# A change to a kernel

A Trainium2 kernel in raw Bass. Each change is traced through the code before it is run; then its result is given, and at the end why.

## The inputs

From the reference program:

~~~python
kernel_name = 'mk_adaln_d1_jaxref_r8_cde214'
_drawn_inputs = setup_inputs
def setup_inputs(seed: int=0):
    np.random.seed(seed)
    _w = jnp.asarray
    def _L0_attn_setup():
        import math
        import jax, jax.numpy as jnp
        import numpy as np
        N_HEADS = 16
        D_EMBED = 128
        key = jax.random.key(seed)
        ks = jax.random.split(key, 5)
        b, l, d = (2, 256, D_EMBED)
        return {'x': jax.random.normal(ks[0], (b, l, d), dtype=jnp.float32), 'w_in': jax.random.normal(ks[1], (3 * d, d), dtype=jnp.float32) * 0.02, 'b_in': jax.random.normal(ks[2], (3 * d,), dtype=jnp.float32) * 0.02, 'w_out': jax.random.normal(ks[3], (d, d), dtype=jnp.float32) * 0.02, 'b_out': jax.random.normal(ks[4], (d,), dtype=jnp.float32) * 0.02}
    _L0_attn_in = _L0_attn_setup()
    def _L0_ffn_setup():
        import jax, jax.numpy as jnp
        import numpy as np
        B, S, D, E, F = (2, 256, 128, 14, 256)
        key = jax.random.key(seed)
        k = jax.random.split(key, 4)
        h = jax.random.normal(k[0], (B, S, D), dtype=jnp.float32)
        router_w = jax.random.normal(k[1], (D, E), dtype=jnp.float32) * 0.02
        w1 = jax.random.uniform(k[2], (E, D, F), dtype=jnp.float32, minval=-1.0, maxval=1.0) * float(np.sqrt(6.0 / D))
        w2 = jax.random.uniform(k[3], (E, F, D), dtype=jnp.float32, minval=-1.0, maxval=1.0) * float(np.sqrt(6.0 / F))
        b1 = jnp.zeros((E, F), dtype=jnp.float32)
        b2 = jnp.zeros((E, D), dtype=jnp.float32)
        return {'h': h, 'router_w': router_w, 'w1': w1, 'b1': b1, 'w2': w2, 'b2': b2}
    _L0_ffn_in = _L0_ffn_setup()
    _L0_c = _w((lambda *s: np.random.randn(*s).astype(np.float32) * 0.05)(32, 128))
    _L0_wmod = _w((lambda *s: np.random.randn(*s).astype(np.float32) * 0.05)(128, 6 * 128) * 128 ** (-0.5))
    _d = {'L0_attn_x': _L0_attn_in['x'], 'L0_attn_w_in': _L0_attn_in['w_in'], 'L0_attn_b_in': _L0_attn_in['b_in'], 'L0_attn_w_out': _L0_attn_in['w_out'], 'L0_attn_b_out': _L0_attn_in['b_out'], 'L0_ffn_router_w': _L0_ffn_in['router_w'], 'L0_ffn_w1': _L0_ffn_in['w1'], 'L0_ffn_b1': _L0_ffn_in['b1'], 'L0_ffn_w2': _L0_ffn_in['w2'], 'L0_ffn_b2': _L0_ffn_in['b2'], 'L0_c': _L0_c, 'L0_wmod': _L0_wmod}
    _x0 = _d['L0_attn_x']
    _d['L0_attn_x'] = jax.random.normal(jax.random.fold_in(jax.random.key(seed), 1), (32, 256, 128), dtype=_x0.dtype)
    del _x0
    return _d
def setup_inputs(seed=0):
    import zlib
    import numpy as np
    out = dict(_drawn_inputs(seed))
    spreads = {'L0_ffn_b1': (0.0, 2.0), 'L0_ffn_b2': (0.0, 2.0)}
    factors = {'L0_attn_w_in': 4.175, 'L0_attn_b_in': 8.0, 'L0_attn_w_out': 4.152, 'L0_attn_b_out': 8.0}
    for name, (base, spread) in spreads.items():
        noise = np.random.default_rng([zlib.crc32(name.encode()), seed]).standard_normal(out[name].shape)
        drawn = base * np.exp(spread * noise) if base else spread * noise
        out[name] = jnp.asarray(drawn.astype(out[name].dtype))
    for name, factor in factors.items():
        out[name] = (out[name] * factor).astype(out[name].dtype)
    return out
~~~

## The kernel

This version passes the check below. Parts that the changes do not touch are left out, as marked.

~~~python
from contextlib import ExitStack
import concourse.bass as bass
from concourse import mybir
from concourse.alu_op_type import AluOpType as ALU
F32 = mybir.dt.float32
BF16 = mybir.dt.bfloat16
I32 = mybir.dt.int32
ACT = mybir.ActivationFunctionType
AX_X = mybir.AxisListType.X
ds = bass.ds
P = 128
D = 128
B = 32
L = 256
LT = L // P
T = B * LT
NTOK = B * L
H = 16
DH = D // H
E = 14
F = 256
FH = F // P
SCALE = float(DH) ** -0.5
EPS = 1e-5
PAIRS = 8
RING = 3
HALF = H // 2
assert PAIRS * 4 == LT * H
Q_PART = [0, 1, 2, 0, 1, 0]
K_PART = [0, 0, 0, 1, 1, 2]
COMBOS = len(Q_PART)
ROWS = 8
ROOM = NTOK + P
PAD_AT = E * ROOM
H2, X2, GW, ID = 0, D, 2 * D, 3 * D
ROW = 3 * D + 1
NO_TOKEN = float(1 << 20)
SLOTS = 16
NT = T + E - 1
TURNS = NT // SLOTS
AT_W1, AT_W2, AT_OUT = 2, 4, 5
BUFS = 4
W1X = F + FH
X_LATE = 12
X_CHUNKS = [(0, 1), (1, 2), (2, 4), (4, 8)] + [(8 + 2 * n, 10 + 2 * n) for n in range(X_LATE)]
MODROWS = 5
MOD_GA, MOD_BIAS, MOD_SCALE, MOD_SHIFT, MOD_GB = range(MODROWS)
def need(eng, sem, value):
    if isinstance(value, int) and value <= 0:
        return
    eng.wait_ge(sem, value)
class Steps:
    def __init__(self, eng, sem, held):
        self.eng, self.sem, self.held, self.n = eng, sem, held, 0
    def then(self, ins):
        self.after(self.did(ins))
    def did(self, ins):
        self.n += 1
        ins.then_inc(self.sem, 1)
        return self.n
    def after(self, n, plain=False):
        self.eng.wait_ge(self.sem, n)
        if plain:
            self.plain()
    def plain(self):
        self.eng.sem_inc(self.held, 1)
class Batch:
    def __init__(self, n):
        self.n = n
    def there(self):
        return 0 <= self.n < B
    def ago(self, j):
        return Batch(self.n - j)
    def slot(self, ring):
        return self.n % ring
    def earlier(self, ring):
        return self.n // ring
    def done(self, ahead=0):
        return min(self.n + 1 + ahead, B)
RING_MOD = 6
PADS_AT = {0: range(0, 5), 1: range(5, 10), 2: range(10, E + 1)}
def over_batches(iteration, drain):
    for k in range(B):
        iteration(Batch(k))
    drain()
def in_range(j):
    return not isinstance(j, int) or 0 <= j < NT
def over_tiles(eng, step, lag):
    for s in range(SLOTS):
        step(s, s, 0)
    with eng.Fori(0, TURNS - 1) as i:
        for s in range(SLOTS):
            step(SLOTS * i + SLOTS + s, s, i + 1)
    for j in range(TURNS * SLOTS, NT + lag):
        step(j, j % SLOTS, j // SLOTS)
def build_adaln_attention_moe(nc, x, w_qkv, b_qk, b_v, w_out, b_out, router_w, w1x, w2, b2, c_t, wmod,
                              ident, before, expert_row, first_row, tile_numbers, token_numbers, out):
    with ExitStack() as ctx:
        def sb(name, shape, dt=F32):
            return ctx.enter_context(nc.sbuf_tensor(name, shape, dt))
        def ps(name, shape, dt=F32):
            return ctx.enter_context(nc.psum_tensor(name, shape, dt))
        def sem(name):
            return ctx.enter_context(nc.semaphore(name))
        def dram(name, shape, dt=F32):
            return nc.dram_tensor(name, shape, dt, kind="Internal").ap()
# ... lines 107 to 116 left out
        w_qk_s = sb("w_qk_s", [P, 2, D])
        b_qk_s = sb("b_qk_s", [P, 2, 2])
# ... lines 119 to 140 left out
        x_s = sb("x_s", [P, T, D])
# ... lines 142 to 146 left out
        mv = sb("mv", [P, 2, LT, 2])
        rstd = sb("rstd", [P, 2, 2 * LT])
        xhat1 = [sb(f"xhat1_{p}", [P, LT, D]) for p in range(2)]
        centred1 = sb("centred1", [P, LT, D])
        xhat2 = sb("xhat2", [P, LT, D])
        h_t = [sb(f"h_t{r}", [P, L]) for r in range(RING_MOD)]
        qk = sb("qk", [P, 2, L])
        rest = sb("rest", [P, 2, L])
        parts = sb("parts", [P, 2, 2, 3, L], BF16)
# ... lines 156 to 169 left out
        first = sb("first", [P, LT, E])
# ... lines 171 to 196 left out
        out_s = [out_room[:, s, :] for s in range(SLOTS)]
        scores = ps("scores", [P, RING, 1024])
        side_a = ps("side_a", [P, 512])
        side_b = ps("side_b", [P, 512])
        xhat_p = side_a[:, 0:L]
        att_p = side_a[:, 0:L]
        v_p = side_a[:, L:2 * L]
        x2_p = side_a[:, 0:L]
        h2_turn = side_b[:, 0:L]
        logit_p = side_b[:, L:L + LT * E]
        rank_p = side_b[:, L + 32:L + 32 + (LT + 1) * E]
        total_p = side_b[:, L + 32 + LT * E:L + 32 + (LT + 1) * E]
        hidden = [scores[:, 0, m * 512:m * 512 + F] for m in range(2)]
        expert_out = [scores[:, 1, m * 512:m * 512 + D] for m in range(2)]
        map_out = [side_a[0:1, n * NT:n * NT + NT] for n in range(2)]
        turned = [scores[:, 2, m * 512:m * 512 + P] for m in range(2)]
        c_loaded = sem("c_loaded")
        wmod_loaded = sem("wmod_loaded")
        w_qk_loaded = sem("w_qk_loaded")
        w_in_loaded = sem("w_in_loaded")
        stacks_set = sem("stacks_set")
        wmod_late_loaded = sem("wmod_late_loaded")
        first_q_ready = sem("first_q_ready")
        first_k_stored = sem("first_k_stored")
        b_qk_turned = sem("b_qk_turned")
        b_taken = sem("b_taken")
        w_moe_loaded = sem("w_moe_loaded")
        x_loaded = [sem(f"x_loaded{n}") for n in range(len(X_CHUNKS))]
        consts_set = sem("consts_set")
        exp_c = sem("exp_c")
        silu_done = sem("silu_done")
        weights_scaled = sem("weights_scaled")
        mod_done = sem("mod_done")
        mod_taken = sem("mod_taken")
        mod_ready = sem("mod_ready")
# ... lines 232 to 241 left out
        rstd_ready = sem("rstd_ready")
        centred = sem("centred")
        xhat1_ready = sem("xhat1_ready")
        xhat1_turned = sem("xhat1_turned")
        h_ready = sem("h_ready")
        q_done = sem("q_done")
        qk_done = sem("qk_done")
        qk_ready = sem("qk_ready")
        parts_ready = sem("parts_ready")
# ... lines 251 to 284 left out
        x_t_ready = sem("x_t_ready")
        w1_ready = sem("w1_ready")
        hid_done = sem("hid_done")
        hid_ready = sem("hid_ready")
        y_done = sem("y_done")
        y_biased = sem("y_biased")
        y_gated = sem("y_gated")
        out_ready = sem("out_ready")
        out_stored = [sem(f"out_stored{s}") for s in range(SLOTS)]
        LOADS_IN = 9
        SETS = 5
        LOADS_STACK = 2 * COMBOS
        LOADS_QK = 3
        LOADS_MOE = 3 * E // 2
        block = ctx.enter_context(nc.Block())
        def load_many(eng, row, at, n, low, high):
            return nc.values_load_multi_w_load_instructions(
                row[0:1, ds(at, n)], (eng.engine,), min_val=low, max_val=high,
                skip_runtime_bounds_check_because="counts and experts are bounded by the shapes")[1]
        def split_by(eng, steps, b):
            eng.wait_ge(qk_ready, b.done())
            need(eng, parts_stored, 16 * b.n - 16)
            if b.n == 2:
                eng.wait_ge(first_k_stored, 16)
            p = b.slot(2)
            steps.plain()
            steps.then(eng.tensor_copy(parts[:, p, :, 0, :], qk[:, :, :]))
            steps.then(eng.tensor_tensor(rest[:, :, :], qk[:, :, :], parts[:, p, :, 0, :], ALU.subtract))
            steps.plain()
            steps.then(eng.tensor_copy(parts[:, p, :, 1, :], rest[:, :, :]))
            eng.tensor_tensor(parts[:, p, :, 2, :], rest[:, :, :], parts[:, p, :, 1, :], ALU.subtract).then_inc(parts_ready, 1)
        def split_first(eng, steps, side, done):
            eng.wait_ge(qk_ready, 1)
            steps.plain()
            steps.then(eng.tensor_copy(parts[:, 0, side, 0, :], qk[:, side, :]))
            steps.then(eng.tensor_tensor(rest[:, side, :], qk[:, side, :], parts[:, 0, side, 0, :], ALU.subtract))
            steps.plain()
            steps.then(eng.tensor_copy(parts[:, 0, side, 1, :], rest[:, side, :]))
            eng.tensor_tensor(parts[:, 0, side, 2, :], rest[:, side, :], parts[:, 0, side, 1, :], ALU.subtract).then_inc(done, 1)
        def load_stacks_by(eng, p, sides):
            for side in sides:
                to, part_of = ((q_stack, Q_PART), (k_stack, K_PART))[side]
                for n, part in enumerate(part_of):
                    src = parts_dram[p, side, part].rearrange("(c g) t -> c (g t)", g=HALF)
                    eng.dma_start(to[p][n:P:ROWS, :, :].rearrange("c g t -> c (g t)"), src).then_inc(stacked[p], 16)
        @block.sync
        def _(sp):
            steps = Steps(sp, sp_held, sp_held)
            sp.dma_start(c_s[:, :], c_t).then_inc(c_loaded, 16)
            def load_x(n):
                t = slice(LT * X_CHUNKS[n][0], LT * X_CHUNKS[n][1])
                sp.dma_start(x_s[:, t, :], x_tiles[:, t, :]).then_inc(x_loaded[n], 16)
            load_x(0)
            sp.dma_start(w_qkv_s[:, :, :], w_qkv).then_inc(w_qk_loaded, 16)
            load_x(1)
            sp.dma_start(w_out_s[:, :], w_out).then_inc(w_in_loaded, 16)
# ... lines 341 to 343 left out
            def store_parts(b):
                p = b.slot(2)
                sp.wait_ge(parts_ready, b.done())
                sp.dma_start(parts_dram[p].rearrange("q s r t -> r (q s) t"),
                             parts[:, p].rearrange("r q s t -> r (q s) t")).then_inc(parts_stored, 16)
                sp.wait_ge(parts_stored, 16 * b.n + 16)
                steps.plain()
            sp.wait_ge(pad_set, 2)
            sp.wait_ge(stacks_set, 4)
            sp.wait_ge(first_q_ready, 1)
            sp.dma_start(parts_dram[0, 0].rearrange("s r t -> r s t"), parts[:, 0, 0]).then_inc(parts_stored, 16)
            sp.wait_ge(parts_stored, 16)
            steps.plain()
            load_stacks_by(sp, 0, (0,))
            load_x(3)
            store_parts(Batch(1))
            sp.wait_ge(mod_ready, 1)
            sp.dma_start(mod_rows, rows_out[:, :, :].rearrange("b r d -> b (r d)")).then_inc(mod_stored, 16)
            load_stacks_by(sp, 1, (0, 1))
            sp.wait_ge(mod_stored, 16)
            def load_late(b):
                if b.n < X_LATE:
                    load_x(len(X_CHUNKS) - X_LATE + b.n)
                k, kind = divmod(b.n - X_LATE, 2)
                if 0 <= k < E // 2:
                    e = slice(2 * k, 2 * k + 2)
                    if kind == 0:
                        sp.dma_start(w1x_s[:, e, :], w1x[:, e, :]).then_inc(w_moe_loaded, 16)
                        sp.dma_start(b2_s[:, e, :], b2[:, 2 * k * D:(2 * k + 2) * D].broadcast_to([P, 2 * D])).then_inc(w_moe_loaded, 16)
                    else:
                        sp.dma_start(w2_s[:, e, :, :], w2[:, e, :, :]).then_inc(w_moe_loaded, 16)
            def pad_front(b):
                for e in PADS_AT.get(b.n, ()):
                    sp.dma_start(table[ROOM * e:ROOM * e + P, :], pad_tile[:, :]).then_inc(pad_stored, 16)
            def iteration(b):
                load_late(b)
                r = b.slot(RING_MOD)
                sp.dma_start(mod_b[r][:, :, :], mod_rows[ds(b.n, 1), :].broadcast_to([P, MODROWS * D])).then_inc(mod_b_loaded[r], 16)
                if b.ago(-2).there():
                    store_parts(b.ago(-2))
                    sp.wait_ge(scored, PAIRS * b.n + PAIRS)
                    load_stacks_by(sp, b.slot(2), (0, 1))
                pad_front(b)
# ... lines 387 to 390 left out
            def load(j, s, turn):
                if s == 0:
                    rows_of_turn[:] = load_many(sp, tile_row, SLOTS * turn, SLOTS, 0, PAD_AT)
                need(sp, out_stored[s], 16 * turn)
                sp.dma_start(rows_in[s][:, :], table[ds(rows_of_turn[s], P), :]).then_inc(rows_loaded[s], 16)
# ... lines 396 to 398 left out
                sp.wait_ge(out_stored[s], 16 * len(range(s, NT, SLOTS)))
        @block.gpsimd
        def _(pool):
            steps = Steps(pool, pool_steps, pool_held)
            pool.memset(ones_s[:, :], 1.0).then_inc(consts_set, 1)
            pool.memset(minus_half[:, :], -0.5).then_inc(consts_set, 1)
            pool.memset(eps_s[:, :], EPS).then_inc(consts_set, 1)
            pool.memset(one_hot[:, :, :], 0.0).then_inc(consts_set, 1)
            pool.memset(batch_s[:, :], L).then_inc(consts_set, 1)
            pool.memset(pad_tile[:, 0:ID], 0.0).then_inc(pad_set, 1)
            pool.memset(pad_tile[:, ID:ROW].bitcast(I32), int(NO_TOKEN)).then_inc(pad_set, 1)
            for stack in (q_stack[1], k_stack[1]):
                pool.memset(stack[:, :, :], 0.0).then_inc(stacks_set, 1)
            pool.wait_ge(consts_set, SETS)
            def mod_row(b, r):
                return mod_b[b.slot(RING_MOD)][:, r:r + 1, :].broadcast_to([P, LT, D])
            def root(count):
                pool.wait_ge(stats, count)
                var = mv[:, :, :, 1:2].rearrange("p k t o -> p (k t o)")
                steps.then(pool.tensor_tensor(rstd[:, 0, :], var, eps_s[:, :], ALU.add))
                pool.tensor_tensor(rstd[:, 1, :], rstd[:, 0, :], minus_half[:, :], ALU.pow).then_inc(rstd_ready, 1)
            def normalise_x(b):
                x_b = x_s[:, ds(LT * b.n, LT), :]
                pool.tensor_tensor(centred1[:, :, :], x_b, mv[:, 0, :, 0:1].broadcast_to([P, LT, D]), ALU.subtract).then_inc(centred, 1)
                pool.wait_ge(rstd_ready, b.n + 1)
                pool.wait_ge(centred, b.done())
                root_of = rstd[:, 1, 0:LT].rearrange("p (t o) -> p t o", o=1).broadcast_to([P, LT, D])
                pool.tensor_tensor(xhat1[b.slot(2)][:, :, :], centred1[:, :, :], root_of, ALU.mult).then_inc(xhat1_ready, 1)
            def attention_rows(b):
                pool.wait_ge(inverted, b.done())
                need(pool, att_turned, b.n)
                def each_head(v):
                    return v.rearrange("p (n o) -> p n o", o=1).broadcast_to([P, LT * H, DH])
                pool.tensor_tensor(att[:, :, :].rearrange("p t (h d) -> p (t h) d", d=DH), each_head(exp_sum[:, b.slot(2), :]),
                                   each_head(inverse[:, :]), ALU.mult).then_inc(att_ready, 1)
            def gate(b):
                pool.wait_ge(mod_b_loaded[b.slot(RING_MOD)], 16 * b.earlier(RING_MOD) + 16)
                need(pool, projected, b.n)
                pool.tensor_tensor(w_gated[:, :], w_out_s[:, :], mod_b[b.slot(RING_MOD)][:, MOD_GA, :], ALU.mult).then_inc(gated, 1)
            def add_bias(b):
                x_b = x_s[:, ds(LT * b.n, LT), :]
                pool.tensor_tensor(x_b, x_b, mod_row(b, MOD_BIAS), ALU.add).then_inc(biased, 1)
            def modulate2(b):
                pool.wait_ge(xhat2_ready, b.done())
                steps.then(pool.tensor_tensor(h_scaled[:, :, :], xhat2[:, :, :], mod_row(b, MOD_SCALE), ALU.mult))
                pool.tensor_tensor(rows[b.slot(3)][:, :, H2:H2 + D], h_scaled[:, :, :], mod_row(b, MOD_SHIFT),
                                   ALU.add).then_inc(h2_ready, 1)
            def scatter(b):
                pool.wait_ge(weighed, b.done())
                r = b.slot(3)
                pool.tensor_tensor(rows[r][:, :, ID:ROW].bitcast(I32), token_id[:, :].rearrange("p (t o) -> p t o", o=1),
                                   batch_s[:, :].rearrange("p (t o) -> p t o", o=1), ALU.add)
                steps.then(pool.tensor_tensor(token_id[:, :], token_id[:, :], batch_s[:, :], ALU.add))
                pool.tensor_tensor(rows[r][:, :, GW:GW + D], mod_row(b, MOD_GB),
                                   weight[:, 1, :].rearrange("p (t o) -> p t o", o=1).broadcast_to([P, LT, D]),
                                   ALU.mult).then_inc(weighted, 1)
                if b.n == 0:
                    pool.wait_ge(pad_stored, 16 * (E + 1))
                pool.wait_ge(placed, b.done())
                pool.wait_ge(weighted, b.done())
                steps.plain()
                for t in range(LT):
                    pool.indirect_dma_start(table, bass.IndirectOffsetOnAxis(ap=place_i[r][:, t:t + 1], axis=0),
                                            rows[r][:, t, :], None).then_inc(scattered[r], 16)
            for n in range(2):
                root(n + 1)
                normalise_x(Batch(n))
            split_first(pool, steps, 1, parts_ready)
            root(3)
            normalise_x(Batch(2))
            split_by(pool, steps, Batch(1))
            pool.wait_ge(w_in_loaded, 16 * LOADS_IN)
            def iteration(b):
                root(b.n + 4)
                if b.ago(1).there():
                    attention_rows(b.ago(1))
                if b.ago(2).there():
                    modulate2(b.ago(2))
                if b.ago(1).there():
                    gate(b.ago(1))
# ... lines 479 to 486 left out
            def drain():
                last = Batch(B - 1)
                root(B + 4)
                modulate2(last.ago(1))
                attention_rows(last)
                gate(last)
                add_bias(last)
                scatter(last.ago(2))
                root(B + 5)
                scatter(last.ago(1))
                scatter(last)
            over_batches(iteration, drain)
            def store(j, s, turn):
                pool.wait_ge(out_ready, j + 1)
                steps.plain()
                pool.indirect_dma_start(out_rows, bass.IndirectOffsetOnAxis(ap=rows_in[s][:, ID:ROW].bitcast(I32), axis=0),
                                        out_s[s][:, :], None, bounds_check=NTOK - 1, oob_is_err=False).then_inc(out_stored[s], 16)
            over_tiles(pool, store, 0)
        @block.scalar
        def _(act):
            act.dma_start(wmod_s[:, 0:2 * D], wmod[:, 0:2 * D]).then_inc(wmod_loaded, 16)
            act.dma_start(ident_s[:, :], ident).then_inc(w_qk_loaded, 16)
            act.wait_ge(c_loaded, 16)
            act.activation(silu_s[:, 0, :], c_s[:, :], ACT.Exp, scale=-1.0).then_inc(exp_c, 1)
            act.dma_start(b_qk_s[:, 0, :], b_qk).then_inc(w_qk_loaded, 16)
            act.dma_start(wmod_s[:, 2 * D:6 * D], wmod[:, 2 * D:6 * D]).then_inc(wmod_late_loaded, 16)
            def exp_pair(b, i):
                act.wait_ge(maxed, PAIRS * b.n + i + 1)
                p, buf = b.slot(2), scores[:, (PAIRS * b.n + i) % RING, :]
                t, g = i // 4, i % 4 * 2
                for k in range(4):
                    n = t * H + k // 2 * HALF + g + k % 2
                    last = act.activation(buf[:, k * L:k * L + L], buf[:, k * L:k * L + L], ACT.Exp,
                                          bias=neg_max[:, p, n:n + 1], accum_out=exp_sum[:, p, n:n + 1])
                last.then_inc(exped, 1)
            def take_att(b):
                act.wait_ge(att_turned, b.done())
                need(act, opt_t_ready, b.n)
                act.copy(att_t[:, :], att_p).then_inc(att_t_ready, 1)
            def router_exp(b):
                act.wait_ge(below_ready, b.done())
                act.activation(exp_l[:, :, :], below[:, :, :], ACT.Exp).then_inc(expl_ready, 1)
            def iteration(b):
                for i in range(PAIRS):
                    exp_pair(b, i)
                    if i == 0 and b.ago(3).there():
                        router_exp(b.ago(3))
                    if i == 4 and b.ago(1).there():
                        take_att(b.ago(1))
            def drain():
                last = Batch(B - 1)
                router_exp(last.ago(2))
                take_att(last)
                router_exp(last.ago(1))
                router_exp(last)
                act.wait_ge(expl_ready, B)
                act.activation(gelu_first[:, :], exp_l[:, 0, 0:2], ACT.Gelu)
            act.dma_start(b_v_s[:, :], b_v.rearrange("o d -> d o")).then_inc(w_in_loaded, 16)
            act.dma_start(before_f[:, :], before).then_inc(w_in_loaded, 16)
            act.dma_start(expert_s[:, :, :], expert_row.broadcast_to([P, 3 * E])).then_inc(w_in_loaded, 16)
            act.dma_start(tile_no[:, :], tile_numbers).then_inc(w_in_loaded, 16)
            act.dma_start(token_id[:, :], token_numbers).then_inc(w_in_loaded, 16)
            act.dma_start(next_row[:, :], first_row.broadcast_to([P, E])).then_inc(w_in_loaded, 16)
            act.wait_ge(stacks_set, 4)
            act.wait_ge(parts_ready, 1)
            act.dma_start(parts_dram[0, 1].rearrange("s r t -> r s t"), parts[:, 0, 1]).then_inc(first_k_stored, 16)
            act.wait_ge(first_k_stored, 16)
            load_stacks_by(act, 0, (1,))
            over_batches(iteration, drain)
            def gelu(j, s, turn):
                if in_range(j):
                    act.wait_ge(x_turned, j + 1)
                    need(act, hid_done, j - BUFS + 1)
                    act.copy(x_t[:, s % BUFS, :], turned[s % 2]).then_inc(x_t_ready, 1)
                if in_range(j - AT_W1):
                    n, k = j - AT_W1, (s - AT_W1) % SLOTS
# ... lines 563 to 570 left out
        def _(pe):
# ... lines 572 to 576 left out
            last.then_inc(mod_done, 1)
            def late_mod():
                pe.wait_ge(wmod_late_loaded, 16)
                for n in range(2):
                    last = pe.matmul(scores[0:B, 0, n * 512:n * 512 + 3 * D], silu, wmod_s[:, n * 3 * D:(n + 1) * 3 * D], start=True, stop=True)
                last.then_inc(mod_done, 1)
            def turn_x(b):
                pe.wait_ge(xhat1_ready, b.done())
                need(pe, h_ready, b.n)
                need(pe, x2_ready, b.n - 3)
                for t in range(LT):
                    last = pe.transpose(xhat_p[:, t * P:t * P + P], xhat1[b.slot(2)][:, t, :], ident_s[:, :])
                last.then_inc(xhat1_turned, 1)
            def project_q(b):
                pe.wait_ge(h_ready, b.done())
                need(pe, qk_ready, b.n)
                need(pe, counted, b.n - 4)
                pe.matmul(side_b[:, 0:L], w_qk_s[:, 0, :], h_t[b.slot(RING_MOD)][:, :], start=True, stop=True)
            def project_k(b):
                pe.matmul(side_b[:, L:2 * L], w_qk_s[:, 1, :], h_t[b.slot(RING_MOD)][:, :], start=True, stop=True).then_inc(qk_done, 1)
            def score(b, i):
                p, c = b.slot(2), (PAIRS * b.n + i) % RING
                if i == 0:
                    pe.wait_ge(stacked[p], 16 * LOADS_STACK * b.earlier(2) + 16 * LOADS_STACK)
                need(pe, exped, PAIRS * b.n + i - RING + 1)
                t, g = i // 4, i % 4 * 2
                for j in range(2):
                    for e in range(2):
                        r = slice(64 * e, 64 * e + 64)
                        at = e * 512 + j * L
                        last = pe.matmul(scores[:, c, at:at + L], q_stack[p][r, g + j, t * P:t * P + P],
                                         k_stack[p][r, g + j, :], start=True, stop=True)
                last.then_inc(scored, 1)
            def turn_att(b):
                pe.wait_ge(att_ready, b.done())
                pe.wait_ge(h_ready, b.done(3))
                if not b.ago(-3).there():
                    need(pe, x2_ready, b.n)
                for t in range(LT):
                    last = pe.transpose(att_p[:, t * P:t * P + P], att[:, t, :], ident_s[:, :])
                last.then_inc(att_turned, 1)
            def project_v(b):
                pe.wait_ge(att_t_ready, b.done())
                pe.matmul(v_p, w_qkv_s[:, 2, :], h_t[b.slot(RING_MOD)][:, :], start=True, stop=True).then_inc(v_done, 1)
            def project_out(b):
                pe.wait_ge(opt_t_ready, b.done())
                pe.wait_ge(gated, b.done())
                for t in range(LT):
                    last = pe.matmul(x2_p[:, t * P:t * P + P], opt_t[:, t * P:t * P + P], w_gated[:, :], start=True, stop=True)
                last.then_inc(projected, 1)
            def turn_h2(b):
                pe.wait_ge(h2_ready, b.done())
                pe.wait_ge(qk_ready, b.done(4))
                if not b.ago(-4).there():
                    need(pe, counted, b.n)
                for t in range(LT):
                    last = pe.transpose(h2_turn[:, t * P:t * P + P], rows[b.slot(3)][:, t, H2:H2 + D], ident_s[:, :])
                last.then_inc(h2_turned, 1)
            def route(b):
                pe.wait_ge(h2_t_ready, b.done())
                for t in range(LT):
                    last = pe.matmul(logit_p[:, t * E:t * E + E], h2_t[:, t * P:t * P + P], router_s[:, :], start=True, stop=True)
                last.then_inc(logits_done, 1)
            def rank(b):
                pe.wait_ge(hot_ready, b.done())
                hot = one_hot[:, :, :].rearrange("p t e -> p (t e)")
                pe.matmul(rank_p, before_s[:, :], hot, start=True, stop=False, skip_group_check=True)
                pe.matmul(rank_p[:, E:3 * E], ones_s[:, :], hot[:, 0:2 * E], start=False, stop=False, skip_group_check=True)
                pe.matmul(total_p, ones_s[:, :], hot[:, 0:E], start=False, stop=True, skip_group_check=True).then_inc(ranked, 1)
            pe.wait_ge(weights_scaled, 3)
            pe.matmul(scores[:, 2, 0:2], ident_qk[:, :], b_qk_s[:, 0, :], start=True, stop=True).then_inc(b_qk_turned, 1)
            for n in range(2):
                turn_x(Batch(n))
                project_q(Batch(n))
                project_k(Batch(n))
                if n == 0:
                    late_mod()
            pe.wait_ge(b_taken, 1)
            pe.wait_ge(mod_taken, 2)
            pe.wait_ge(w_in_loaded, 16 * LOADS_IN)
            def iteration(b):
                score(b, 0)
                if b.ago(2).there():
                    project_out(b.ago(2))
                score(b, 1)
                if b.ago(3).there():
                    rank(b.ago(3))
                score(b, 2)
                if b.ago(-2).there():
# ... lines 666 to 730 left out
        def _(dve):
            steps = Steps(dve, dve_steps, dve_held)
            dve.memset(mv[:, :, :, :], 1.0)
            for stack in (q_stack[0], k_stack[0]):
                dve.memset(stack[:, :, :], 0.0).then_inc(stacks_set, 1)
            dve.wait_ge(exp_c, 1)
            steps.then(dve.tensor_scalar(silu_s[:, 0, :], silu_s[:, 0, :], 1.0, None, ALU.add))
            steps.then(dve.reciprocal(silu_s[:, 1, :], silu_s[:, 0, :]))
            dve.tensor_tensor(silu_s[:, 2, :], c_s[:, :], silu_s[:, 1, :], ALU.mult).then_inc(silu_done, 1)
            step = {}
            def sums_of_rows(src, bn, key):
                for t in range(LT):
                    last = dve.bn_stats(bn[:, t, :], src(t))
                step[key] = steps.did(last)
            def x_row(b, t):
                return x_s[:, ds(LT * b.n + t, 1), :].rearrange("p t d -> p (t d)")
            def x2_row(b, t):
                return rows[b.slot(3)][:, t, X2:X2 + D]
            def stats_x(b):
                for n, chunk in enumerate(X_CHUNKS):
                    if b.n == chunk[0]:
                        dve.wait_ge(x_loaded[n], 16)
                sums_of_rows(lambda t: x_row(b, t), bn1, "x")
            def stats_x2(b):
                dve.wait_ge(x2_ready, b.done())
                steps.plain()
                sums_of_rows(lambda t: x2_row(b, t), bn2, "rows")
            def means(of_x, of_rows, taken=0):
                if of_x:
                    need(dve, xhat1_ready, taken)
                    steps.after(step["x"], plain=True)
                    for t in range(LT):
                        last = dve.bn_aggr(mv[:, 0, t, :], bn1[:, t, :])
                if of_rows:
                    steps.after(step["rows"], plain=True)
                    for t in range(LT):
                        last = dve.bn_aggr(mv[:, 1, t, :], bn2[:, t, :])
                last.then_inc(stats, 1)
            def normalise_x2(b, count):
                dve.wait_ge(rstd_ready, count)
                need(dve, h2_ready, b.n)
                for t in range(LT):
                    last = dve.tensor_scalar(xhat2[:, t, :], x2_row(b, t), mv[:, 1, t, 0:1], rstd[:, 1, LT + t:LT + t + 1],
                                             ALU.subtract, ALU.mult)
                last.then_inc(xhat2_ready, 1)
            def own_h2(b, count):
                dve.wait_ge(h2_ready, b.n)
                for t in range(LT):
                    step["scaled"] = steps.did(dve.scalar_tensor_tensor(
                        out=h_scaled[:, t, :], in0=x2_row(b, t), scalar=mv[:, 1, t, 0:1], in1=mod_b[b.slot(RING_MOD)][:, MOD_SCALE, :],
                        op0=ALU.subtract, op1=ALU.mult))
                dve.wait_ge(rstd_ready, count)
                steps.after(step["scaled"])
                for t in range(LT):
# ... lines 785 to 788 left out
            def make_h(b):
                dve.wait_ge(xhat1_turned, b.done())
                dve.tensor_scalar(h_t[b.slot(RING_MOD)][:, :], xhat_p, scale_a[:, ds(b.n, 1)], shift_a[:, ds(b.n, 1)],
                                  ALU.mult, ALU.add).then_inc(h_ready, 1)
            def take_qk(b):
                dve.wait_ge(qk_done, b.done())
                need(dve, parts_ready, b.n)
                dve.tensor_tensor(qk[:, :, :], side_b[:, :].rearrange("p (s t) -> p s t", s=2),
                                  b_qk_s[:, 1, :].rearrange("p (s o) -> p s o", o=1).broadcast_to([P, 2, L]), ALU.add).then_inc(qk_ready, 1)
            def row_max(b, i):
                dve.wait_ge(scored, PAIRS * b.n + i + 1)
                t, g = i // 4, i % 4 * 2
                to = neg_max[:, b.slot(2), t * H:t * H + H].rearrange("p (e g) -> p e g", e=2)[:, :, g:g + 2]
                dve.tensor_reduce(to, scores[:, (PAIRS * b.n + i) % RING, :].rearrange("p (e j m) -> p e j m", e=2, j=2),
                                  AX_X, ALU.max, negate=True).then_inc(maxed, 1)
            def invert_sums(b):
                dve.wait_ge(exped, PAIRS * b.n + PAIRS)
                need(dve, att_ready, b.n)
                dve.reciprocal(inverse[:, :], exp_sum[:, b.slot(2), :]).then_inc(inverted, 1)
            def weigh_values(b):
                dve.wait_ge(v_done, b.done())
                dve.scalar_tensor_tensor(out=opt_t[:, :], in0=v_p, scalar=b_v_s[:, 0:1], in1=att_t[:, :],
                                         op0=ALU.add, op1=ALU.mult).then_inc(opt_t_ready, 1)
            def take_h2(b):
                dve.wait_ge(h2_turned, b.done())
                need(dve, logits_done, b.n)
                dve.tensor_copy(h2_t[:, :], h2_turn).then_inc(h2_t_ready, 1)
            def residual(b):
                dve.wait_ge(projected, b.done())
                dve.wait_ge(biased, b.done())
                r = b.slot(3)
                need(dve, scattered[r], 16 * LT * b.earlier(3))
                dve.tensor_tensor(rows[r][:, :, X2:X2 + D], x2_p.rearrange("p (t d) -> p t d", t=LT),
                                  x_s[:, ds(LT * b.n, LT), :], ALU.add).then_inc(x2_ready, 1)
            def bcast(v):
                return v.rearrange("p (t o) -> p t o", o=1).broadcast_to([P, LT, E])
            def per_tile(v):
                return v.rearrange("p (o e) -> p o e", o=1).broadcast_to([P, LT, E])
            logits = logit_p.rearrange("p (t e) -> p t e", t=LT)
            def highest(b):
                dve.wait_ge(logits_done, b.done())
                step["top"] = steps.did(dve.tensor_reduce(top[:, :], logits, AX_X, ALU.max))
            def compare(b):
                steps.after(step["top"])
                dve.tensor_tensor(below[:, :, :], logits, bcast(top[:, :]), ALU.subtract).then_inc(below_ready, 1)
            def candidates(b):
                dve.wait_ge(below_ready, b.done())
                step["first"] = steps.did(dve.scalar_tensor_tensor(out=first[:, :, :], in0=below[:, :, :], scalar=0.0,
                                                    in1=per_tile(expert_s[:, 0, :]), op0=ALU.is_ge, op1=ALU.mult))
            def choose(b):
                steps.after(step["first"])
                step["rank"] = steps.did(dve.tensor_reduce(rank_top[:, :], first[:, :, :], AX_X, ALU.max))
            def mark(b):
                steps.after(step["rank"])
                dve.tensor_tensor(one_hot[:, 0:LT, :], first[:, :, :], bcast(rank_top[:, :]), ALU.is_equal).then_inc(hot_ready, 1)
            def find_place(b):
                dve.wait_ge(ranked, b.done())
                step["place"] = steps.did(dve.tensor_tensor(place[:, 0], rank_p[:, 0:LT * E].rearrange("p (t e) -> p t e", t=LT),
                                                            per_tile(next_row[:, :]), ALU.add))
            def own_place(b):
                steps.after(step["place"])
                dve.tensor_tensor(next_row[:, :], next_row[:, :], total_p, ALU.add).then_inc(counted, 1)
                step["own"] = steps.did(dve.tensor_tensor(place[:, 1], place[:, 0], one_hot[:, 0:LT, :], ALU.mult))
            def note_place(b):
                steps.after(step["own"])
                dve.tensor_reduce(place_i[b.slot(3)][:, :], place[:, 1], AX_X, ALU.max).then_inc(placed, 1)
            def weigh(b):
                dve.wait_ge(expl_ready, b.done())
                step["weight"] = steps.did(dve.tensor_reduce(weight[:, 0, :], exp_l[:, :, :], AX_X, ALU.add))
            def invert_weight(b):
                steps.after(step["weight"])
                need(dve, weighted, b.n)
                dve.reciprocal(weight[:, 1, :], weight[:, 0, :]).then_inc(weighed, 1)
            stats_x(Batch(0))
            means(True, False)
            dve.wait_ge(w_qk_loaded, 16 * LOADS_QK)
            dve.tensor_copy(ident_qk[:, :].rearrange("p (e d g) -> p e d g", e=2, d=DH),
                            ident_s[:, :].rearrange("p (e g d) -> p e d g", e=2, g=HALF)).then_inc(weights_scaled, 1)
            for n in range(2):
                dve.tensor_scalar(w_qk_s[:, n, :].rearrange("p (e d g) -> p e d g", e=2, d=DH),
                                  w_qkv_s[:, n, :].rearrange("p (e g d) -> p e d g", e=2, g=HALF),
                                  (SCALE, 1.0)[n], None, ALU.mult).then_inc(weights_scaled, 1)
            dve.wait_ge(mod_done, 1)
            dve.tensor_copy(shift_a[:, :], scores[:, 1, 0:B])
            steps.then(dve.tensor_scalar(scale_a[:, :], scores[:, 1, 512:512 + B], 1.0, None, ALU.add))
            make_h(Batch(0))
            dve.wait_ge(b_qk_turned, 1)
            steps.plain()
            dve.tensor_scalar(b_qk_s[:, 1, 0:1], scores[:, 2, 0:1], SCALE, None, ALU.mult)
            steps.then(dve.tensor_copy(b_qk_s[:, 1, 1:2], scores[:, 2, 1:2]))
            dve.sem_inc(b_taken, 1)
            stats_x(Batch(1))
            dve.wait_ge(xhat1_ready, 1)
            steps.plain()
            means(True, False)
            take_qk(Batch(0))
            split_first(dve, steps, 0, first_q_ready)
            make_h(Batch(1))
            stats_x(Batch(2))
            dve.wait_ge(xhat1_ready, 2)
            steps.plain()
            means(True, False)
            dve.wait_ge(consts_set, SETS)
            def take_mod():
                dve.wait_ge(mod_done, 2)
                for n in range(2):
                    dve.tensor_copy(mod_s[:, n * 3 * D:(n + 1) * 3 * D], scores[0:B, 0, n * 512:n * 512 + 3 * D]).then_inc(mod_taken, 1)
            def modulate():
                dve.wait_ge(mod_taken, 2)
# ... lines 898 to 912 left out
            modulate()
            dve.wait_ge(xhat1_ready, 3)
            steps.plain()
            dve.tensor_copy(before_s[:, :], before_f[:, :])
            dve.tensor_scalar(next_row[:, :], next_row[:, :], float(P), None, ALU.add)
            def prepare_map():
                e_row = expert_s[0:NT, 1, :]
                of_e = e_row.rearrange("p (e o) -> p e o", o=1).broadcast_to([NT, E, E])
                than_e = e_row.rearrange("p (o e) -> p o e", o=1).broadcast_to([NT, E, E])
                dve.tensor_tensor(below_it[:, :, :], of_e, than_e, ALU.is_gt)
                dve.memset(sums_of[:, 0, :], 1.0)
                steps.then(dve.tensor_copy(sums_of[:, 1, :], e_row))
                for v in (expert_now, expert_late, tile_row):
                    steps.then(dve.memset(v[:, :], 0))
# ... lines 927 to 1040 left out
            dve.scalar_tensor_tensor(out=map_f[:, 4:5], in0=map_f[:, 0:1], scalar=tile_no[:, 0:1], in1=map_f[:, 2:3],
                                     op0=ALU.mult, op1=ALU.add).then_inc(map_set, 1)
            dve.wait_ge(map_turned, 1)
            dve.tensor_copy(expert_now[:, 0:NT], map_out[0])
            dve.tensor_copy(expert_late[:, AT_W2:NT + AT_W2], map_out[0])
            dve.tensor_scalar(tile_row[:, 0:NT], map_out[1], float(PAD_AT), None, ALU.add).then_inc(map_ready, 1)
            dve.wait_ge(map_ready, 1)
            dve.wait_ge(w_moe_loaded, 16 * LOADS_MOE)
            now, late = [], []
            def tile(j, s, turn):
# ... lines 1051 to 1054 left out
                if in_range(n):
                    dve.wait_ge(y_done, n + 1)
                    dve.tensor_tensor(y_biased_s[:, k % 2, :], expert_out[k % 2],
                                      b2_s[:, ds(late[s], 1), :].rearrange("p o d -> p (o d)"), ALU.add).then_inc(y_biased, 1)
                if in_range(j):
                    need(dve, hid_ready, j - BUFS + 1)
                    dve.tensor_copy(w1_e[:, s % BUFS, :], w1x_s[:, ds(now[s], 1), :].rearrange("p o f -> p (o f)")).then_inc(w1_ready, 1)
                if in_range(n):
                    dve.wait_ge(y_biased, n + 1)
                    dve.tensor_tensor(y_gated_s[:, k % 2, :], y_biased_s[:, k % 2, :], rows_in[k][:, GW:GW + D],
                                      ALU.mult).then_inc(y_gated, 1)
                n, k = j - AT_OUT, (s - AT_OUT) % SLOTS
                if in_range(n):
                    dve.wait_ge(y_gated, n + 1)
                    dve.tensor_tensor(out_s[k][:, :], y_gated_s[:, k % 2, :], rows_in[k][:, X2:X2 + D], ALU.add).then_inc(out_ready, 1)
            over_tiles(dve, tile, AT_OUT)
def _laid_out(inp):
# ... lines 1072 to 1098 left out
def kernel(**inputs):
# ... lines 1100 to 1105 left out
    for name, a in arrays.items():
        feeds[f"in_{name}_dram"] = a
        args.append(nc.dram_tensor(f"in_{name}_dram", a.shape, mybir.dt.from_np(a.dtype), kind="ExternalInput").ap())
    args.append(nc.dram_tensor("out_0_dram", (B, L, D), F32, kind="ExternalOutput").ap())
# ... lines 1110 to 1113 left out
~~~

## The check

Each version is built for the chip and then run in the instruction-level simulator with its race detector on. The run must end, and the outputs must be finite and agree with the reference within bounds. A version can fail by a data race, a semaphore race, a deadlock, NaN or inf, wrong values, a read of memory that it has not written, or a refusal by the build. The simulator fills memory that was never written with NaN and refuses most reads of bytes that still belong to an earlier tile. The race detector takes semaphore waits and drains, with what follows from them, as order. Queue order serves between TensorE's matmuls and transposes, except in the row-tile case below; on another engine it does not order a compute instruction's write after an earlier compute instruction's read, whatever the distance. It also counts as data races, when nothing orders them, two engines on one PSUM bank and 32-partition quadrant, reads included; two matmuls from different row tiles of one tiling mode into one bank and quadrant; and two Pool instructions in which different Q7 cores both read or both write the same 16 partitions, the cores being counted from each operand's start partition. A wait on an engine's compute instruction covers its earlier compute instructions. Most reads of SBUF or PSUM bytes last written under another tensor's name are refused, padding included.

## Change 1, to the kernel above

~~~diff
--- before.py
+++ after.py
@@ -206,6 +206,7 @@
         logit_p = side_b[:, L:L + LT * E]
         rank_p = side_b[:, L + 32:L + 32 + (LT + 1) * E]
         total_p = side_b[:, L + 32 + LT * E:L + 32 + (LT + 1) * E]
+        first_qk = [scores[:, 2, 512:512 + L], scores[:, 1, 0:L]]
         hidden = [scores[:, 0, m * 512:m * 512 + F] for m in range(2)]
         expert_out = [scores[:, 1, m * 512:m * 512 + D] for m in range(2)]
         map_out = [side_a[0:1, n * NT:n * NT + NT] for n in range(2)]
@@ -216,6 +217,11 @@
         w_in_loaded = sem("w_in_loaded")
         stacks_set = sem("stacks_set")
         wmod_late_loaded = sem("wmod_late_loaded")
+        b_qk_loaded = sem("b_qk_loaded")
+        first_q_done = sem("first_q_done")
+        first_high = sem("first_high")
+        first_rest = sem("first_rest")
+        first_middle = sem("first_middle")
         first_q_ready = sem("first_q_ready")
         first_k_stored = sem("first_k_stored")
         b_qk_turned = sem("b_qk_turned")
@@ -294,7 +300,7 @@
         LOADS_IN = 9
         SETS = 5
         LOADS_STACK = 2 * COMBOS
-        LOADS_QK = 3
+        LOADS_QK = 2
         LOADS_MOE = 3 * E // 2
         block = ctx.enter_context(nc.Block())
         def load_many(eng, row, at, n, low, high):
@@ -313,14 +319,6 @@
             steps.plain()
             steps.then(eng.tensor_copy(parts[:, p, :, 1, :], rest[:, :, :]))
             eng.tensor_tensor(parts[:, p, :, 2, :], rest[:, :, :], parts[:, p, :, 1, :], ALU.subtract).then_inc(parts_ready, 1)
-        def split_first(eng, steps, side, done):
-            eng.wait_ge(qk_ready, 1)
-            steps.plain()
-            steps.then(eng.tensor_copy(parts[:, 0, side, 0, :], qk[:, side, :]))
-            steps.then(eng.tensor_tensor(rest[:, side, :], qk[:, side, :], parts[:, 0, side, 0, :], ALU.subtract))
-            steps.plain()
-            steps.then(eng.tensor_copy(parts[:, 0, side, 1, :], rest[:, side, :]))
-            eng.tensor_tensor(parts[:, 0, side, 2, :], rest[:, side, :], parts[:, 0, side, 1, :], ALU.subtract).then_inc(done, 1)
         def load_stacks_by(eng, p, sides):
             for side in sides:
                 to, part_of = ((q_stack, Q_PART), (k_stack, K_PART))[side]
@@ -355,11 +353,11 @@
             sp.wait_ge(parts_stored, 16)
             steps.plain()
             load_stacks_by(sp, 0, (0,))
-            load_x(3)
             store_parts(Batch(1))
             sp.wait_ge(mod_ready, 1)
             sp.dma_start(mod_rows, rows_out[:, :, :].rearrange("b r d -> b (r d)")).then_inc(mod_stored, 16)
             load_stacks_by(sp, 1, (0, 1))
+            load_x(3)
             sp.wait_ge(mod_stored, 16)
             def load_late(b):
                 if b.n < X_LATE:
@@ -408,7 +406,7 @@
             pool.memset(pad_tile[:, 0:ID], 0.0).then_inc(pad_set, 1)
             pool.memset(pad_tile[:, ID:ROW].bitcast(I32), int(NO_TOKEN)).then_inc(pad_set, 1)
             for stack in (q_stack[1], k_stack[1]):
-                pool.memset(stack[:, :, :], 0.0).then_inc(stacks_set, 1)
+                pool.memset(stack[:, :, :].bitcast(F32), 0.0).then_inc(stacks_set, 1)
             pool.wait_ge(consts_set, SETS)
             def mod_row(b, r):
                 return mod_b[b.slot(RING_MOD)][:, r:r + 1, :].broadcast_to([P, LT, D])
@@ -460,10 +458,9 @@
                 for t in range(LT):
                     pool.indirect_dma_start(table, bass.IndirectOffsetOnAxis(ap=place_i[r][:, t:t + 1], axis=0),
                                             rows[r][:, t, :], None).then_inc(scattered[r], 16)
-            for n in range(2):
-                root(n + 1)
-                normalise_x(Batch(n))
-            split_first(pool, steps, 1, parts_ready)
+            root(1)
+            root(2)
+            normalise_x(Batch(1))
             root(3)
             normalise_x(Batch(2))
             split_by(pool, steps, Batch(1))
@@ -508,7 +505,7 @@
             act.dma_start(ident_s[:, :], ident).then_inc(w_qk_loaded, 16)
             act.wait_ge(c_loaded, 16)
             act.activation(silu_s[:, 0, :], c_s[:, :], ACT.Exp, scale=-1.0).then_inc(exp_c, 1)
-            act.dma_start(b_qk_s[:, 0, :], b_qk).then_inc(w_qk_loaded, 16)
+            act.dma_start(b_qk_s[:, 0, :], b_qk).then_inc(b_qk_loaded, 16)
             act.dma_start(wmod_s[:, 2 * D:6 * D], wmod[:, 2 * D:6 * D]).then_inc(wmod_late_loaded, 16)
             def exp_pair(b, i):
                 act.wait_ge(maxed, PAIRS * b.n + i + 1)
@@ -547,6 +544,16 @@
             act.dma_start(tile_no[:, :], tile_numbers).then_inc(w_in_loaded, 16)
             act.dma_start(token_id[:, :], token_numbers).then_inc(w_in_loaded, 16)
             act.dma_start(next_row[:, :], first_row.broadcast_to([P, E])).then_inc(w_in_loaded, 16)
+            first = [parts[:, 0, side, :, :] for side in range(2)]
+            act.wait_ge(b_taken, 1)
+            act.wait_ge(first_q_done, 1)
+            act.activation(first[0][:, 0, :], first_qk[0], ACT.Identity, bias=b_qk_s[:, 1, 0:1]).then_inc(first_high, 1)
+            act.wait_ge(qk_done, 1)
+            act.activation(first[1][:, 0, :], first_qk[1], ACT.Identity, bias=b_qk_s[:, 1, 1:2]).then_inc(first_high, 1)
+            act.wait_ge(first_rest, 1)
+            act.copy(first[0][:, 1, :], rest[:, 0, :]).then_inc(first_middle, 1)
+            act.wait_ge(qk_ready, 1)
+            act.copy(first[1][:, 1, :], rest[:, 1, :]).then_inc(first_middle, 1)
             act.wait_ge(stacks_set, 4)
             act.wait_ge(parts_ready, 1)
             act.dma_start(parts_dram[0, 1].rearrange("s r t -> r s t"), parts[:, 0, 1]).then_inc(first_k_stored, 16)
@@ -644,13 +651,16 @@
                 pe.matmul(rank_p[:, E:3 * E], ones_s[:, :], hot[:, 0:2 * E], start=False, stop=False, skip_group_check=True)
                 pe.matmul(total_p, ones_s[:, :], hot[:, 0:E], start=False, stop=True, skip_group_check=True).then_inc(ranked, 1)
             pe.wait_ge(weights_scaled, 3)
+            pe.wait_ge(b_qk_loaded, 16)
             pe.matmul(scores[:, 2, 0:2], ident_qk[:, :], b_qk_s[:, 0, :], start=True, stop=True).then_inc(b_qk_turned, 1)
-            for n in range(2):
-                turn_x(Batch(n))
-                project_q(Batch(n))
-                project_k(Batch(n))
-                if n == 0:
-                    late_mod()
+            turn_x(Batch(0))
+            pe.wait_ge(h_ready, 1)
+            pe.matmul(first_qk[0], w_qk_s[:, 0, :], h_t[0][:, :], start=True, stop=True).then_inc(first_q_done, 1)
+            pe.matmul(first_qk[1], w_qk_s[:, 1, :], h_t[0][:, :], start=True, stop=True).then_inc(qk_done, 1)
+            late_mod()
+            turn_x(Batch(1))
+            project_q(Batch(1))
+            project_k(Batch(1))
             pe.wait_ge(b_taken, 1)
             pe.wait_ge(mod_taken, 2)
             pe.wait_ge(w_in_loaded, 16 * LOADS_IN)
@@ -871,18 +881,27 @@
             dve.wait_ge(mod_done, 1)
             dve.tensor_copy(shift_a[:, :], scores[:, 1, 0:B])
             steps.then(dve.tensor_scalar(scale_a[:, :], scores[:, 1, 512:512 + B], 1.0, None, ALU.add))
+            dve.wait_ge(rstd_ready, 1)
+            for t, done in enumerate((centred, xhat1_ready)):
+                dve.tensor_scalar(xhat1[0][:, t, :], x_s[:, t, :], mv[:, 0, t, 0:1], rstd[:, 1, t:t + 1],
+                                  ALU.subtract, ALU.mult).then_inc(done, 1)
+            stats_x(Batch(1))
+            dve.wait_ge(xhat1_ready, 1)
+            steps.plain()
+            means(True, False)
             make_h(Batch(0))
             dve.wait_ge(b_qk_turned, 1)
             steps.plain()
             dve.tensor_scalar(b_qk_s[:, 1, 0:1], scores[:, 2, 0:1], SCALE, None, ALU.mult)
-            steps.then(dve.tensor_copy(b_qk_s[:, 1, 1:2], scores[:, 2, 1:2]))
-            dve.sem_inc(b_taken, 1)
-            stats_x(Batch(1))
-            dve.wait_ge(xhat1_ready, 1)
-            steps.plain()
-            means(True, False)
-            take_qk(Batch(0))
-            split_first(dve, steps, 0, first_q_ready)
+            dve.tensor_copy(b_qk_s[:, 1, 1:2], scores[:, 2, 1:2]).then_inc(b_taken, 1)
+            dve.wait_ge(b_taken, 1)
+            for side, done in enumerate((first_rest, qk_ready)):
+                dve.wait_ge(first_high, side + 1)
+                dve.scalar_tensor_tensor(out=rest[:, side, :], in0=first_qk[side], scalar=b_qk_s[:, 1, side:side + 1],
+                                         in1=parts[:, 0, side, 0, :], op0=ALU.add, op1=ALU.subtract).then_inc(done, 1)
+            for side, done in enumerate((first_q_ready, parts_ready)):
+                dve.wait_ge(first_middle, side + 1)
+                dve.tensor_tensor(parts[:, 0, side, 2, :], rest[:, side, :], parts[:, 0, side, 1, :], ALU.subtract).then_inc(done, 1)
             make_h(Batch(1))
             stats_x(Batch(2))
             dve.wait_ge(xhat1_ready, 2)
~~~

### Trace

1. The hunks in order.
- `first_qk`: `[0]` is `scores[:, 2, 512:768]`, `[1]` is `scores[:, 1, 0:256]`. A `scores` row holds 3 × 1024 fp32, so ring slot c covers banks 2c and 2c+1 of the tensor. `first_qk[0]` lies in bank 5 and `first_qk[1]` in bank 2.
- Five new semaphores: `b_qk_loaded`, `first_q_done`, `first_high`, `first_rest`, `first_middle`.
- `LOADS_QK` goes from 3 to 2.
- `split_first` is removed, with its wait on `qk_ready` and its increment of `done`.
- SP: `load_x(3)` moves behind `load_stacks_by(sp, 1, (0, 1))`.
- Pool: memset of the slot-1 stacks through an F32 view.
- Pool: `normalise_x(Batch(0))` and the k split go; `root(1)` and `root(2)` become neighbours.
- ACT: the `b_qk` load increments `b_qk_loaded`.
- ACT: two Identity activations and two copies write `parts[:, 0]`.
- PE: batch 0's q and k go to `first_qk`.
- DVE: normalises batch 0, moves `stats_x(Batch(1))` up, drops `take_qk(Batch(0))`, computes `rest` and part 2.

2. Load counts. `w_qk_loaded` gets 16 from `w_qkv_s` and 16 from `ident_s`, total 32 = `16 * LOADS_QK`. The bias matmul now has `pe.wait_ge(b_qk_loaded, 16)` in front of it, which covers its read of `b_qk_s[:, 0, :]`.

3. `mv` and `rstd` across `root(1)` and `root(2)`.
- DVE `means` number 1 gives `stats` = 1. `root(1)` reads `mv` variances, writes `rstd[:, 0]`, waits, writes `rstd[:, 1]`, and `rstd_ready` = 1.
- DVE waits `rstd_ready >= 1`, reads `mv[:, 0, t, 0:1]` and `rstd[:, 1, t:t+1]`, and gives `centred` = 1 and `xhat1_ready` = 1.
- Can `means` number 2 overwrite `mv` under those reads? `dve.wait_ge(xhat1_ready, 1)` precedes it and covers both tensor_scalars. The Pool read of `mv` lies behind `rstd_ready`.
- Can `root(2)` overwrite `rstd` early? It waits `stats >= 2`, which follows `xhat1_ready` 1, which follows `rstd_ready` 1. Both the Pool read of `rstd[:, 0]` and the DVE read of `rstd[:, 1]` are finished.
- `normalise_x(Batch(1))` raises `centred` to 2 and waits `rstd_ready >= 2` and `centred >= 2`. The Pool increments of `centred` and `xhat1_ready` follow the DVE ones through `stats` 2, so each count has one meaning.

4. `first_qk[1]`, bank 2, against the modulation read. `dve.tensor_copy(shift_a[:, :], scores[:, 1, 0:B])` reads bank 2, and `steps.then` on the next instruction waits for both. `make_h(Batch(0))` comes later and gives `h_ready` = 1. `pe.wait_ge(h_ready, 1)` stands before the matmul into `first_qk[1]`, so the write follows the read.

5. `first_qk[0]`, bank 5, against the bias in bank 4. DVE reads `scores[:, 2, 0:1]` and `[:, 2, 1:2]` in bank 4 while PE may write columns 512 to 767, bank 5. The Trainium skill, PSUM — Partial Sum Buffer, states that collisions are per bank and quadrant and that different banks run clean. Each matmul output is 256 fp32 inside one bank with `start=True`.

6. ACT and DVE on the same banks.
- Bank 5: PE write, `first_q_done` 1, ACT read, `first_high` 1, DVE read, `first_rest` 1.
- Bank 2: PE write, `qk_done` 1, ACT read, `first_high` 2, DVE read, `qk_ready` 1.
- While DVE reads bank 5, ACT may read bank 2 and `late_mod` writes banks 0 and 1. No pair shares a bank.
- Could ACT's first activation overlap the DVE read of bank 4? `act.wait_ge(b_taken, 1)` excludes it, and the banks differ as well.

7. Bias and SBUF bytes. `b_taken` now rides on the copy instruction and covers the earlier `tensor_scalar`, so both columns of `b_qk_s[:, 1]` are written before ACT reads them. DVE has its own `dve.wait_ge(b_taken, 1)`. Then:
- ACT writes part 0 in bf16, and DVE reads it after `first_high >= side + 1`.
- DVE writes `rest[:, 0]` (`first_rest`) and `rest[:, 1]` (`qk_ready`), and ACT waits on exactly these before copying to part 1.
- DVE waits `first_middle >= side + 1`, which also places its own `rest` write earlier, and writes part 2.
- `first_q_ready` releases SP's store of `parts[:, 0, 0]`, and `parts_ready` 1 releases ACT's store of `parts[:, 0, 1]`; parts 0 and 1 are behind those through the chain.

8. Operand legality and values. `scalar_tensor_tensor` takes one tensor from PSUM, one bf16 tensor and one fp32 pointer scalar from SBUF, all from partition 0. ACT reads PSUM and writes SBUF. Both pointer scalars of the new `tensor_scalar` are fp32. `rest` = (psum + bias) − part 0, against the very part 0 that ACT stored, so the three parts still sum to the biased value. The q bias carries `SCALE`, as do the q weights. The name `first` in the ACT block is local to that function, and the DVE block still sees the SBUF tensor.

9. Later users of banks 2 and 5. `score(0, 1)` writes banks 2 and 3, `score(0, 2)` banks 4 and 5. `score(b, 0)` waits `stacked[0] >= 16 * 12`, which needs ACT's k loads, behind `parts_ready` 1. That increment is on the last DVE instruction of the split and follows `first_middle` 2, so all DVE and ACT reads are done.

10. Batch 1 with `take_qk(Batch(0))` gone. `project_q(Batch(1))` waits `h_ready >= 2` and `qk_ready >= 1`, the latter now from the side-1 `rest` instruction; `side_b` has no earlier reader in the printed lines. `qk_done` reaches 2 at `project_k(Batch(1))`. `take_qk(Batch(1))` waits `parts_ready >= 1` inside its definition. `split_by(Batch(1))` waits `qk_ready >= 2` before rewriting `rest`, so that write follows the last batch-0 reads. Batch 2 waits `first_k_stored` and `parts_stored >= 16` before reusing `parts[:, 0]`.

11. Deadlock by the later `load_x(3)`? Chunk 3 is (4, 8), first needed at `stats_x(Batch(4))`. It now sits behind `parts_ready >= 2`, `mod_ready >= 1` and no other wait. Pool's `split_by(Batch(1))` needs `stats` 3 and `qk_ready` 2, both from batches below 3 in the prologue. The prologue chain ACT, DVE, PE is acyclic: `h_ready` 1, `b_taken`, `first_q_done`, `first_high`, `first_rest`, `qk_ready`, `first_middle`. `turn_x(Batch(1))` needs `xhat1_ready` 2, which Pool gives after `stats` 2 alone. The call site of `stats_x(Batch(4))` and the increment of `mod_ready` are in left-out lines of `modulate` and `iteration`.

12. The F32 view of the stacks. The declaration of `q_stack` and `k_stack` is left out. `score` reads 256 columns per row, an even count, and zero bits are zero in either type. The tensor name is unchanged and `stacks_set` still counts 4.

13. Weighing. No unordered access, ambiguous count or cycle shows in the printed lines. The riskiest new access is the PE write to `first_qk[1]` over the bank that held `shift_a`'s source, closed by `pe.wait_ge(h_ready, 1)` behind `steps.then`. Next is the shared `centred` and `xhat1_ready` counts, closed by `pool.wait_ge(stats, count)`. The remaining risk lies in the left-out lines. The version should pass.

Verdict before the run: it passes the check (chance of passing: 77 in 100).

### Result

The version passed the check. It also gave the right result on a Trainium2 chip.

## Why change 1 passed

A near version failed with a data race:

~~~text
PsumBankConflict: PSUM bank conflict (core 0): Activation READ(side_b) and the earlier PE WRITE(side_b) both use PSUM bank 7, partitions 0-31, and nothing orders them: the earlier instruction is PE instruction #7 and engine Activation is only synchronized with PE instructions through #6.
Prior Instruction I-4605 :  PE Matmult out=[dt.float32@side_b_set+256:[[512, 128], [1, 256]]] in=[dt.float32@h_t0_set:[[256, 128], [1, 256]], dt.float32@w_qk_s_set+128:[[256, 128], [1, 128]]] start_tensor_calc=True stop_tensor_calc=True tile_size=(128, 128) tile_position=(0, 0)  update:S[qk_done]++1
[cut]
~~~

From that version to this one (the hunks that bear on the fault; one other is left out):

~~~diff
--- before.py
+++ after.py
@@ -207,4 +207,5 @@
         rank_p = side_b[:, L + 32:L + 32 + (LT + 1) * E]
         total_p = side_b[:, L + 32 + LT * E:L + 32 + (LT + 1) * E]
+        first_qk = [scores[:, 2, 512:512 + L], scores[:, 1, 0:L]]
         hidden = [scores[:, 0, m * 512:m * 512 + F] for m in range(2)]
         expert_out = [scores[:, 1, m * 512:m * 512 + D] for m in range(2)]
@@ -547,7 +548,7 @@
             act.wait_ge(b_taken, 1)
             act.wait_ge(first_q_done, 1)
-            act.activation(first[0][:, 0, :], side_b[:, 0:L], ACT.Identity, bias=b_qk_s[:, 1, 0:1]).then_inc(first_high, 1)
+            act.activation(first[0][:, 0, :], first_qk[0], ACT.Identity, bias=b_qk_s[:, 1, 0:1]).then_inc(first_high, 1)
             act.wait_ge(qk_done, 1)
-            act.activation(first[1][:, 0, :], side_b[:, L:2 * L], ACT.Identity, bias=b_qk_s[:, 1, 1:2]).then_inc(first_high, 1)
+            act.activation(first[1][:, 0, :], first_qk[1], ACT.Identity, bias=b_qk_s[:, 1, 1:2]).then_inc(first_high, 1)
             act.wait_ge(first_rest, 1)
             act.copy(first[0][:, 1, :], rest[:, 0, :]).then_inc(first_middle, 1)
@@ -598,7 +599,5 @@
                 need(pe, qk_ready, b.n)
                 need(pe, counted, b.n - 4)
-                last = pe.matmul(side_b[:, 0:L], w_qk_s[:, 0, :], h_t[b.slot(RING_MOD)][:, :], start=True, stop=True)
-                if b.n == 0:
-                    last.then_inc(first_q_done, 1)
+                pe.matmul(side_b[:, 0:L], w_qk_s[:, 0, :], h_t[b.slot(RING_MOD)][:, :], start=True, stop=True)
             def project_k(b):
                 pe.matmul(side_b[:, L:2 * L], w_qk_s[:, 1, :], h_t[b.slot(RING_MOD)][:, :], start=True, stop=True).then_inc(qk_done, 1)
@@ -655,10 +654,12 @@
             pe.wait_ge(b_qk_loaded, 16)
             pe.matmul(scores[:, 2, 0:2], ident_qk[:, :], b_qk_s[:, 0, :], start=True, stop=True).then_inc(b_qk_turned, 1)
-            for n in range(2):
-                turn_x(Batch(n))
-                project_q(Batch(n))
-                project_k(Batch(n))
-                if n == 0:
-                    late_mod()
+            turn_x(Batch(0))
+            pe.wait_ge(h_ready, 1)
+            pe.matmul(first_qk[0], w_qk_s[:, 0, :], h_t[0][:, :], start=True, stop=True).then_inc(first_q_done, 1)
+            pe.matmul(first_qk[1], w_qk_s[:, 1, :], h_t[0][:, :], start=True, stop=True).then_inc(qk_done, 1)
+            late_mod()
+            turn_x(Batch(1))
+            project_q(Batch(1))
+            project_k(Batch(1))
             pe.wait_ge(b_taken, 1)
             pe.wait_ge(mod_taken, 2)
~~~

The change lets ACT start on batch 0's q as soon as the q matmul ends: `act.wait_ge(first_q_done, 1)` covers that matmul and PE's earlier ones, while the k matmul behind it may still be writing PSUM. The deciding rule is that two engines must not use one bank and 32-partition quadrant at once, even at different columns. The check states it, and the Trainium skill, PSUM — Partial Sum Buffer, gives it as a measured hardware error.

The near version kept q in `side_b[:, 0:L]` and k in `side_b[:, L:2 * L]`. `side_b` is 512 fp32, one bank. Its message names the PE write I-4605 at `side_b_set+256`, which increments `qk_done`, as PE instruction #7, with Activation synchronized only through #6. The message is cut before the read. Of the two ACT reads of `side_b` in the diff, the second waits on `qk_done`, which I-4605 itself increments, so the read is the first Identity activation, whose wait stops one matmul short. In the kernel before the change both halves also shared `side_b`, protected by `dve.wait_ge(qk_done, b.done())` in `take_qk`, which came after both writes.

The line `first_qk = [scores[:, 2, 512:512 + L], scores[:, 1, 0:L]]` puts q in bank 5 and k in bank 2 of `scores`. ACT's q read overlaps the k write on another bank, its k read waits on `qk_done`, and DVE follows each through `first_high`.

The trace in hindsight. Steps 1 and 6 decided it: they placed `first_qk[0]` in bank 5 and `first_qk[1]` in bank 2 and gave each bank an ordered chain. One clause of step 11 is false: the moved `load_x(3)` also sits behind `sp.wait_ge(parts_stored, 16 * b.n + 16)` in `store_parts(Batch(1))`, a wait for 32 that SP's own two stores meet, so no cycle follows from it. Step 6 did not name the pair that broke the near version, ACT's q read against the k matmul, and step 13 ranked the `shift_a` read as riskiest instead. Step 10 rested on a left-out call of `take_qk(Batch(1))`, step 11 on left-out lines for `mod_ready` and `stats_x(Batch(4))`, step 12 on the left-out stack declaration. The pass settles these doubts: the later `load_x(3)` does not deadlock and the F32 view builds.

To carry over. When a PSUM reader is made to wait on an earlier matmul so that it starts sooner, list the matmuls issued after that one and check that none writes the same bank and quadrant unless something orders it behind the read; two halves of one 512-column fp32 tensor are one bank.
